# A change to a kernel

A Trainium2 kernel in Tile for eight cores. Each change is traced through the code before it is run; then its result is given, and at the end why.

## The inputs

From the reference program:

~~~python
kernel_name = 'mk_seq_postln_d1_jaxref_r4_2e2900'
~~~

The reference program's inputs, by name, type and shape, before any split over the cores:

~~~text
L0_attn_x: bfloat16 [8, 512, 256]
L0_attn_w_q: bfloat16 [256, 256]
L0_attn_b_q: bfloat16 [256]
L0_attn_w_k: bfloat16 [256, 256]
L0_attn_b_k: bfloat16 [256]
L0_attn_w_v: bfloat16 [256, 256]
L0_attn_b_v: bfloat16 [256]
L0_attn_w_o: bfloat16 [256, 256]
L0_attn_b_o: bfloat16 [256]
L0_ffn_router_w: bfloat16 [7, 256]
L0_ffn_routing_bias: bfloat16 [7]
L0_ffn_sw1: bfloat16 [704, 256]
L0_ffn_sw2: bfloat16 [256, 704]
L0_ffn_sw3: bfloat16 [704, 256]
L0_ffn_ew1: bfloat16 [7, 704, 256]
L0_ffn_ew2: bfloat16 [7, 256, 704]
L0_ffn_ew3: bfloat16 [7, 704, 256]
~~~

## The kernel

This version passes the check below. Lines that stand in the diff are not repeated here, as marked.

~~~python
# ... lines 1 to 4 stand in the diff
I32 = mybir.dt.int32
# ... lines 6 to 11 stand in the diff
def kernel(tc, ins, outs):
    nc = tc.nc
    out = outs[0][:]
    ins = {k: v[:] for k, v in ins.items()}
    P = 128
    NE = 7
# ... lines 18 to 24 stand in the diff
        tc.psum_pool(name="one", bufs=4) as onep,
    ):
        def big(dtype=F32):
            return bigp.tile([P, 1024], F32, name="big")
        def one(dtype=F32):
            n = 512 if dtype == F32 else 1024
            return onep.tile([P, n], dtype, name="one")
        xn = cp.tile([P, 4, 256], BF16, name="xn")
        wq = cp.tile([P, 2, 256], BF16, name="wq")
        wk = cp.tile([P, 2, 256], BF16, name="wk")
        wv = cp.tile([P, 2, 256], BF16, name="wv")
        wo = cp.tile([P, 2, 256], BF16, name="wo")
        bqk = cp.tile([P, 4], BF16, name="bqk")
        bvb = cp.tile([P, 256], BF16, name="bvb")
# ... lines 39 to 84 stand in the diff
        mskq = cp.tile([P, 2], F32, name="mskq")
# ... lines 86 to 105 stand in the diff
        for k in range(2):
# ... lines 107 to 184 stand in the diff
            nc.vector.bn_stats(out=st[:], in_=src)
# ... lines 186 to 297 stand in the diff
            nc.tensor.matmul(ps[:, t * P:(t + 1) * P], lhsT=slot[:, t:t + 1].to_broadcast([P, P]), rhs=identf[:],
                             start=True, stop=True)
# ... lines 300 to 325 stand in the diff
                for jj in range(3):
                    j = half * 3 + jj
                    for w in range(2):
# ... lines 329 to 357 stand in the diff
~~~

## The check

Each version is built for the chip and then run in the instruction-level simulator with its race detector on. The run must end, and the outputs must be finite and agree with the reference within bounds. A version can fail by a data race, a semaphore race, a deadlock, NaN or inf, wrong values, a read of memory that it has not written, or a refusal by the build. The simulator fills memory that was never written with NaN and refuses most reads of bytes that still belong to an earlier tile. Tile gives a tile its slot at its first write; tiles of one tag take their slots in the order in which the code first writes them, while other ready work may be reordered; a deadlock over slots is found when the kernel is built.

## Change 1, to the kernel above

~~~diff
--- before.py
+++ after.py
@@ -1,4 +1,6 @@
+from contextlib import ExitStack
 from concourse import bass, mybir
+from concourse.libnrt import PhysicalAddress, get_dma_mask_from_physical, logical_to_physical_core_id
 AX = ("core_a", "core_b", "hbm")
 F32 = mybir.dt.float32
 BF16 = mybir.dt.bfloat16
@@ -6,6 +8,7 @@
 ACT = mybir.ActivationFunctionType
 ALU = mybir.AluOpType
 X = mybir.AxisListType.X
+ET = mybir.EngineType
 GROUPS = [list(range(8))]
 def input_shard_spec():
     return {"L0_attn_x": (AX, None, None)}
@@ -18,7 +21,6 @@
     x_d = ins["L0_attn_x"]
     with (
         tc.sbuf_pool(name="const", bufs=1) as cp,
-        tc.sbuf_pool(name="alias", bufs=1) as ap_,
         tc.sbuf_pool(name="work", bufs=2) as wp,
         tc.sbuf_pool(name="pt", bufs=4) as ptp,
         tc.psum_pool(name="big", bufs=2) as bigp,
@@ -39,46 +41,51 @@
         bob = cp.tile([P, 256], BF16, name="bob")
         rwn = cp.tile([NE, 256], BF16, name="rwn")
         rbb = cp.tile([P, NE], BF16, name="rbb")
-        wnA = ap_.tile([P, 8192], BF16, name="A")
-        wn = [wnA[0:88, i * 2048:(i + 1) * 2048].rearrange("p (j c) -> p j c", j=8) for i in range(4)]
-        wn1, wn3 = wn[0:2], wn[2:4]
-        wn2 = [cp.tile([P, 2, 768], BF16, name=f"wn2_{i}") for i in range(2)]
+        wn1 = cp.tile([88, 8, 256], BF16, name="wn1")
+        wn3 = cp.tile([88, 8, 256], BF16, name="wn3")
+        wn2 = cp.tile([P, 2, 768], BF16, name="wn2")
+        nc.vector.memset(wn2[:, :, 704:768], 0.0)
         nc.sync.dma_start(out=xn[:], in_=x_d[0].rearrange("(t p) c -> p t c", p=P))
+        nc.scalar.dma_start(out=wk[:], in_=ins["L0_attn_w_k"].rearrange("(k p) n -> p k n", p=P))
         nc.scalar.dma_start(out=wq[:], in_=ins["L0_attn_w_q"].rearrange("(k p) n -> p k n", p=P))
-        nc.scalar.dma_start(out=wk[:], in_=ins["L0_attn_w_k"].rearrange("(k p) n -> p k n", p=P))
-        nc.gpsimd.dma_start(out=bqk[:, 0:2], in_=ins["L0_attn_b_q"].rearrange("(m p) -> p m", p=P))
-        nc.gpsimd.dma_start(out=bqk[:, 2:4], in_=ins["L0_attn_b_k"].rearrange("(m p) -> p m", p=P))
+        nc.sync.dma_start(out=bqk[:, 0:2], in_=ins["L0_attn_b_q"].rearrange("(m p) -> p m", p=P))
+        nc.sync.dma_start(out=bqk[:, 2:4], in_=ins["L0_attn_b_k"].rearrange("(m p) -> p m", p=P))
         pid = nc.sync.partition_id()
         ex = ((7 - pid) * 7) // 8
-        def one_of(name):
-            return ins[name][bass.ds(ex, 1)].rearrange("o a b -> (o a) b")
-        for i in range(2):
-            nc.vector.memset(wn2[i][:, :, 704:768], 0.0)
-        for i, (n1, n3, n2) in enumerate((
-                (one_of("L0_ffn_ew1"), one_of("L0_ffn_ew3"), one_of("L0_ffn_ew2")),
-                (ins["L0_ffn_sw1"], ins["L0_ffn_sw3"], ins["L0_ffn_sw2"]))):
-            nc.sync.dma_start(out=wn1[i], in_=n1.rearrange("(j p) c -> p j c", p=88))
-            nc.sync.dma_start(out=wn3[i], in_=n3.rearrange("(j p) c -> p j c", p=88))
-            nc.sync.dma_start(out=wn2[i][:, :, 0:704], in_=n2.rearrange("(k p) i -> p k i", p=P))
+        def load_ffn(n1, n3, n2):
+            nc.sync.dma_start(out=wn1[:], in_=n1.rearrange("(j p) c -> p j c", p=88))
+            nc.sync.dma_start(out=wn3[:], in_=n3.rearrange("(j p) c -> p j c", p=88))
+            nc.sync.dma_start(out=wn2[:, :, 0:704], in_=n2.rearrange("(k p) i -> p k i", p=P))
+        with tc.If(pid == 7) as cmp:
+            load_ffn(ins["L0_ffn_sw1"], ins["L0_ffn_sw3"], ins["L0_ffn_sw2"])
+        with cmp.Else():
+            load_ffn(*(ins[k][bass.ds(ex, 1)].rearrange("o a b -> (o a) b")
+                       for k in ("L0_ffn_ew1", "L0_ffn_ew3", "L0_ffn_ew2")))
         nc.scalar.dma_start(out=wv[:], in_=ins["L0_attn_w_v"].rearrange("(k p) n -> p k n", p=P))
         nc.scalar.dma_start(out=wo[:], in_=ins["L0_attn_w_o"].rearrange("(k p) n -> p k n", p=P))
+        es = ExitStack()
+        es.enter_context(tc.manual_schedule(engines={ET.PE, ET.Activation, ET.DVE, ET.Pool}))
+        ident = cp.tile([P, P], BF16, name="ident")
+        nc.vector.memset(ident[:], 1.0)
+        nc.gpsimd.affine_select(out=ident[:], in_=ident[:], pattern=[[1, P]], compare_op=ALU.is_equal,
+                                fill=0.0, base=0, channel_multiplier=-1)
+        pidx = cp.tile([P, 1], I32, name="pidx")
+        nc.gpsimd.iota(pidx[:], pattern=[[0, 1]], base=0, channel_multiplier=1)
         nc.gpsimd.dma_start(out=bvb[:], in_=ins["L0_attn_b_v"].partition_broadcast(P))
         nc.gpsimd.dma_start(out=bob[:], in_=ins["L0_attn_b_o"].partition_broadcast(P))
         nc.gpsimd.dma_start(out=rwn[:], in_=ins["L0_ffn_router_w"])
         nc.gpsimd.dma_start(out=rbb[:], in_=ins["L0_ffn_routing_bias"].partition_broadcast(P))
-        ident = cp.tile([P, P], BF16, name="ident")
-        nc.vector.memset(ident[:], 1.0)
-        nc.gpsimd.affine_select(out=ident[:], in_=ident[:], pattern=[[1, P]], compare_op=ALU.is_equal,
-                                fill=0.0, base=0, channel_multiplier=-1)
         identf = cp.tile([P, P], F32, name="identf")
         nc.vector.tensor_copy(out=identf[:], in_=ident[:])
         ones = cp.tile([P, P], BF16, name="ones")
         nc.vector.memset(ones[:], 1.0)
+        mhalf = cp.tile([P, 1], F32, name="mhalf")
+        nc.vector.memset(mhalf[:], -0.5)
+        vaug = cp.tile([P, 4, 16, 17], BF16, name="vaug")
+        nc.vector.memset(vaug[:], 1.0)
         ut = cp.tile([P, P], BF16, name="ut")
         nc.gpsimd.affine_select(out=ut[:], in_=ones[:], pattern=[[1, P]], compare_op=ALU.is_gt,
                                 fill=0.0, base=0, channel_multiplier=-1)
-        pidx = cp.tile([P, 1], I32, name="pidx")
-        nc.gpsimd.iota(pidx[:], pattern=[[0, 1]], base=0, channel_multiplier=1)
         podd_i = cp.tile([P, 1], I32, name="podd_i")
         nc.vector.tensor_scalar(out=podd_i[:], in0=pidx[:], scalar1=4, scalar2=1,
                                 op0=ALU.arith_shift_right, op1=ALU.bitwise_and)
@@ -86,20 +93,14 @@
         nc.vector.tensor_scalar(out=mskq[:, 1:2], in0=podd_i[:], scalar1=0.25, scalar2=None, op0=ALU.mult)
         nc.vector.tensor_scalar(out=mskq[:, 0:1], in0=mskq[:, 1:2], scalar1=-1.0, scalar2=0.25,
                                 op0=ALU.mult, op1=ALU.add)
-        iota7 = cp.tile([P, 4, NE], F32, name="iota7")
-        nc.gpsimd.iota(iota7[:], pattern=[[0, 4], [1, NE]], base=0, channel_multiplier=0,
-                       allow_small_or_imprecise_dtypes=True)
-        iota7k = cp.tile([P, 4, NE], F32, name="iota7k")
-        nc.gpsimd.iota(iota7k[:], pattern=[[0, 4], [1024, NE]], base=0, channel_multiplier=0,
-                       allow_small_or_imprecise_dtypes=True)
-        islot = cp.tile([P, NE, P], F32, name="islot")
-        nc.gpsimd.iota(islot[:], pattern=[[1024, NE], [1, P]], base=0, channel_multiplier=0,
-                       allow_small_or_imprecise_dtypes=True)
-        pslot = cp.tile([P, NE], F32, name="pslot")
-        nc.gpsimd.iota(pslot[:], pattern=[[1024, NE]], base=0, channel_multiplier=1,
-                       allow_small_or_imprecise_dtypes=True)
-        mhalf = cp.tile([P, 1], F32, name="mhalf")
-        nc.vector.memset(mhalf[:], -0.5)
+        def iota_f(name, shape, pattern, base=0, cm=0):
+            t = cp.tile(shape, F32, name=name)
+            nc.gpsimd.iota(t[:], pattern=pattern, base=base, channel_multiplier=cm, allow_small_or_imprecise_dtypes=True)
+            return t
+        rev7 = iota_f("rev7", [P, NE], [[-1, NE]], base=NE)
+        iota7k = iota_f("iota7k", [P, NE], [[1024, NE]])
+        pslot = iota_f("pslot", [P, NE], [[1024, NE]], cm=1)
+        islot = iota_f("islot", [P, NE, P], [[1024, NE], [1, P]])
         bqkf = cp.tile([P, 4], F32, name="bqkf")
         nc.vector.tensor_copy(out=bqkf[:], in_=bqk[:])
         xT = cp.tile([P, 2, 512], BF16, name="xT")
@@ -107,78 +108,67 @@
             ps = one(BF16)
             for t in range(4):
                 nc.tensor.transpose(ps[:, t * P:(t + 1) * P], xn[:, t, k * P:(k + 1) * P], ident[:])
-            nc.scalar.copy(xT[:, k, :], ps[:, 0:512])
+            (nc.scalar.copy if k else nc.vector.tensor_copy)(xT[:, k, :], ps[:, 0:512])
         qeo = cp.tile([P, 2, 2, 512], BF16, name="qeo")
         kT = cp.tile([P, 2, 512], BF16, name="kT")
-        for m in range(2):
+        def k_proj(m):
             ps = one()
             for k in range(2):
                 nc.tensor.matmul(ps[:], lhsT=wk[:, k, m * P:(m + 1) * P], rhs=xT[:, k, :], start=k == 0, stop=k == 1)
             nc.scalar.activation(kT[:, m, :], ps[:], ACT.Identity, bias=bqkf[:, 2 + m:3 + m])
+        def q_proj(m):
             ps = one()
             for k in range(2):
                 nc.tensor.matmul(ps[:], lhsT=wq[:, k, m * P:(m + 1) * P], rhs=xT[:, k, :], start=k == 0, stop=k == 1)
             for par in range(2):
                 nc.vector.tensor_scalar(out=qeo[:, m, par, :], in0=ps[:], scalar1=bqkf[:, m:m + 1],
                                         scalar2=mskq[:, par:par + 1], op0=ALU.add, op1=ALU.mult)
-        vaug = cp.tile([P, 4, 16, 17], BF16, name="vaug")
-        nc.vector.memset(vaug[:], 1.0)
-        for t in range(4):
+        def v_proj(t):
             ps = one()
             for k in range(2):
                 nc.tensor.matmul(ps[:, 0:256], lhsT=xT[:, k, t * P:(t + 1) * P], rhs=wv[:, k, :], start=k == 0, stop=k == 1)
             nc.vector.tensor_tensor(out=vaug[:, t, :, 0:16], in0=ps[:, 0:256].rearrange("p (h d) -> p h d", d=16),
                                     in1=bvb[:].rearrange("p (h d) -> p h d", d=16), op=ALU.add)
         xb = cp.tile([P, 4, 256], F32, name="xb")
-        for t in range(4):
+        def xb_add(t):
             nc.gpsimd.tensor_tensor(out=xb[:, t, :], in0=xn[:, t, :], in1=bob[:], op=ALU.add)
         rwT = cp.tile([P, 2, NE], F32, name="rwT")
-        ps = one(BF16)
-        for k in range(2):
-            nc.tensor.transpose(ps[:, k * 8:k * 8 + NE], rwn[:, k * P:(k + 1) * P], ident[0:NE, 0:NE])
-        nc.vector.tensor_copy(out=rwT[:], in_=ps[:, 0:16].rearrange("p (k e) -> p k e", k=2)[:, :, 0:NE])
+        def rw_transpose():
+            ps = one(BF16)
+            for k in range(2):
+                nc.tensor.transpose(ps[:, k * 8:k * 8 + NE], rwn[:, k * P:(k + 1) * P], ident[0:NE, 0:NE])
+            nc.vector.tensor_copy(out=rwT[:], in_=ps[:, 0:16].rearrange("p (k e) -> p k e", k=2)[:, :, 0:NE])
         WN = (1408, 1408, 1536)
         stg = [cp.tile([P, n], BF16, name=f"stg{i}") for i, n in enumerate(WN)]
-        wall = [cp.tile([P, 8, n], BF16, name=f"wall{i}") for i, n in enumerate(WN)]
-        wsh = [cp.tile([P, n + 64], BF16, name=f"wsh{i}") for i, n in enumerate(WN)]
-        def w13_transpose(dst, wn):
-            for k in range(2):
-                ps = one(BF16)
-                for j in range(8):
-                    nc.tensor.transpose(ps[:, j * 88:(j + 1) * 88], wn[:, j, k * P:(k + 1) * P], ident[0:88, 0:88])
-                nc.vector.tensor_copy(out=dst[:, k * 704:(k + 1) * 704], in_=ps[:, 0:704])
-        def w2_transpose(dst, wn):
-            dv = dst[:, 0:1536].rearrange("p (j c) -> p j c", j=6)
-            for k in range(2):
-                ps = one(BF16)
-                for j in range(6):
-                    nc.tensor.transpose(ps[:, j * P:(j + 1) * P], wn[:, k, j * P:(j + 1) * P], ident[:])
-                nc.vector.tensor_copy(out=dv[:, :, k * P:(k + 1) * P],
-                                      in_=ps[:, 0:768].rearrange("p (j c) -> p j c", j=6))
-        w13_transpose(stg[0], wn1[0])
-        w13_transpose(stg[1], wn3[0])
-        w2_transpose(stg[2], wn2[0])
-        with tc.collective(replica_groups=GROUPS, shared_outs=[w[:] for w in wall], sems=3) as cc:
-            for g in range(3):
-                cc.remote_dma_broadcast_einops(wall[g][:], stg[g][:], remote_sem=cc.sems[g], repeat="R p f -> S p R f")
-            for g in range(3):
-                cc.wait_inc(cc.sems[g], 16, acquire=[wall[g][:]])
+        wall = [cp.tile([P, 8, n] if i == 2 else [P, 8 * n + 64], BF16, name=f"wall{i}") for i, n in enumerate(WN)]
+        wdst = [wall[0][:, 0:8 * 1408].rearrange("p (r f) -> p r f", r=8),
+                wall[1][:, 0:8 * 1408].rearrange("p (r f) -> p r f", r=8), wall[2][:]]
+        def w13_transpose(g, wn, k):
+            ps = one(BF16)
+            for j in range(8):
+                nc.tensor.transpose(ps[:, j * 88:(j + 1) * 88], wn[:, j, k * P:(k + 1) * P], ident[0:88, 0:88])
+            nc.vector.tensor_copy(out=stg[g][:, k * 704:(k + 1) * 704], in_=ps[:, 0:704])
+        def w2_transpose(k):
+            ps = one(BF16)
+            for j in range(6):
+                nc.tensor.transpose(ps[:, j * P:(j + 1) * P], wn2[:, k, j * P:(j + 1) * P], ident[:])
+            nc.vector.tensor_copy(out=stg[2][:].rearrange("p (j c) -> p j c", j=6)[:, :, k * P:(k + 1) * P],
+                                  in_=ps[:, 0:768].rearrange("p (j c) -> p j c", j=6))
         for i in range(2):
-            nc.vector.memset(wsh[i][:, 1408:1472], 0.0)
-        w13_transpose(wsh[0], wn1[1])
-        w13_transpose(wsh[1], wn3[1])
-        w2_transpose(wsh[2], wn2[1])
+            nc.vector.memset(wall[i][:, 8 * 1408:], 0.0)
+        ccs = ExitStack()
+        cc = ccs.enter_context(tc.collective(replica_groups=GROUPS, shared_outs=wdst, sems=3))
+        def send_w(g):
+            cc.remote_dma_broadcast_einops(wdst[g], stg[g][:], remote_sem=cc.sems[g], repeat="R p f -> S p R f")
         def wup(e, w, k, j):
-            src = wsh[w][:] if e == 0 else wall[w][:].rearrange("p r f -> p (r f)")
-            o = (0 if e == 0 else (7 - e) * 1408) + k * 704 + j * P
-            return src[:, o:o + P]
+            o = (7 - e) * 1408 + k * 704 + j * P
+            return wall[w][:, o:o + P]
         def wdn(e, j):
-            return wsh[2][:, j * 256:(j + 1) * 256] if e == 0 else wall[2][:, 7 - e, j * 256:(j + 1) * 256]
+            return wall[2][:, 7 - e, j * 256:(j + 1) * 256]
         x1 = cp.tile([P, 4, 256], F32, name="x1")
         x1b = cp.tile([P, 4, 256], BF16, name="x1b")
         x1T = cp.tile([P, 2, 512], BF16, name="x1T")
-        lgs = cp.tile([P, 4, NE], F32, name="lgs")
-        def layernorm(dst, src):
+        def ln_stats(src):
             st = wp.tile([P, 6], F32, name="st")
             mv = wp.tile([P, 2], F32, name="mv")
             rs = wp.tile([P, 1], F32, name="rs")
@@ -186,112 +176,200 @@
             nc.vector.bn_aggr(out=mv[:], in_=st[:])
             nc.vector.tensor_scalar(out=rs[:], in0=mv[:, 1:2], scalar1=1e-5, scalar2=None, op0=ALU.add)
             nc.gpsimd.tensor_tensor(out=rs[:], in0=rs[:], in1=mhalf[:], op=ALU.pow)
+            return mv, rs
+        def ln_norm(dst, src, stats):
+            mv, rs = stats
             nc.vector.tensor_scalar(out=dst, in0=src, scalar1=mv[:, 0:1], scalar2=rs[:], op0=ALU.subtract, op1=ALU.mult)
+        groups = []
         for si in (3, 2, 1, 0):
+            for m in range(2):
+                for pars in (((0,), (1,)) if si >= 2 else ((0, 1),)):
+                    for jp in range(2):
+                        groups.append((si, m, pars, jp))
+        def scores(g):
+            si, m, pars, jp = g
             n = (si + 1) * P
-            av = one()
-            for m in range(2):
-                for par in range(2):
-                    for jp in range(2):
-                        sc = big()
-                        for b in range(2):
-                            j = jp * 2 + b
-                            for ti in range(si + 1):
-                                nc.tensor.matmul(sc[:, b * 512 + ti * P:b * 512 + (ti + 1) * P],
-                                                 lhsT=kT[32 * j:32 * j + 32, m, ti * P:(ti + 1) * P],
-                                                 rhs=qeo[32 * j:32 * j + 32, m, par, si * P:(si + 1) * P],
-                                                 start=True, stop=True)
-                        pT = ptp.tile([P, 2, 512], BF16, name="pT")
-                        nc.scalar.activation(pT[:, :, 0:n], sc[:].rearrange("p (b n) -> p b n", b=2)[:, :, 0:n], ACT.Exp)
-                        nc.gpsimd.affine_select(out=pT[:, :, si * P:n], in_=pT[:, :, si * P:n],
-                                                pattern=[[0, 2], [1, P]], compare_op=ALU.is_ge, fill=0.0,
-                                                base=0, channel_multiplier=-1)
-                        for b in range(2):
-                            h = m * 8 + (jp * 2 + b) * 2 + par
-                            for ti in range(si + 1):
-                                nc.tensor.matmul(av[:, h * 17:(h + 1) * 17], lhsT=pT[:, b, ti * P:(ti + 1) * P],
-                                                 rhs=vaug[:, ti, h, :], start=ti == 0, stop=ti == si)
-            avv = av[:, 0:272].rearrange("p (h d) -> p h d", d=17)
-            rec = wp.tile([P, 16], F32, name="rec")
-            nc.vector.reciprocal(out=rec[:], in_=avv[:, :, 16])
-            o = wp.tile([P, 256], BF16, name="o")
-            nc.vector.tensor_tensor(out=o[:].rearrange("p (h d) -> p h d", d=16), in0=avv[:, :, 0:16],
-                                    in1=rec[:].unsqueeze(2).to_broadcast([P, 16, 16]), op=ALU.mult)
-            ps = one(BF16)
+            nb = n * len(pars)
+            sc = big()
+            for q, par in enumerate(pars):
+                for ti in range(si + 1):
+                    for b in range(2):
+                        j = jp * 2 + b
+                        o = b * 512 + q * n + ti * P
+                        nc.tensor.matmul(sc[:, o:o + P], lhsT=kT[32 * j:32 * j + 32, m, ti * P:(ti + 1) * P],
+                                         rhs=qeo[32 * j:32 * j + 32, m, par, si * P:(si + 1) * P], start=True, stop=True)
+            pT = ptp.tile([P, 2, 512], BF16, name="pT")
+            nc.scalar.activation(pT[:, :, 0:nb], sc[:].rearrange("p (b n) -> p b n", b=2)[:, :, 0:nb], ACT.Exp)
+            for q in range(len(pars)):
+                d = pT[:, :, q * n + si * P:(q + 1) * n]
+                nc.gpsimd.affine_select(out=d, in_=d, pattern=[[0, 2], [1, P]], compare_op=ALU.is_ge, fill=0.0,
+                                        base=0, channel_multiplier=-1)
+            return pT
+        def attn_v(g, pT, av):
+            si, m, pars, jp = g
+            n = (si + 1) * P
+            for q, par in enumerate(pars):
+                for b in range(2):
+                    h = m * 8 + (jp * 2 + b) * 2 + par
+                    for ti in range(si + 1):
+                        nc.tensor.matmul(av[:, h * 17:(h + 1) * 17], lhsT=pT[:, b, q * n + ti * P:q * n + (ti + 1) * P],
+                                         rhs=vaug[:, ti, h, :], start=ti == 0, stop=ti == si)
+        oh = cp.tile([P, 4, NE], BF16, name="oh")
+        pm = cp.tile([P, 4], F32, name="pm")
+        slot = cp.tile([P, 4], F32, name="slot")
+        pf = cp.tile([P, 4, NE * P], BF16, name="pf")
+        ORDER = (3, 2, 1, 0)
+        def tail_steps(si, av):
+            st = {}
+            def s0():
+                avv = av[:, 0:272].rearrange("p (h d) -> p h d", d=17)
+                rec = wp.tile([P, 16], F32, name="rec")
+                nc.vector.reciprocal(out=rec[:], in_=avv[:, :, 16])
+                st["o"] = o = wp.tile([P, 256], BF16, name="o")
+                nc.vector.tensor_tensor(out=o[:].rearrange("p (h d) -> p h d", d=16), in0=avv[:, :, 0:16],
+                                        in1=rec[:].unsqueeze(2).to_broadcast([P, 16, 16]), op=ALU.mult)
+            def s1():
+                ps = one(BF16)
+                for k in range(2):
+                    nc.tensor.transpose(ps[:, k * P:(k + 1) * P], st["o"][:, k * P:(k + 1) * P], ident[:])
+                st["oT"] = oT = wp.tile([P, 256], BF16, name="oT")
+                nc.vector.tensor_copy(out=oT[:], in_=ps[:, 0:256])
+            def s2():
+                ps = one()
+                for k in range(2):
+                    nc.tensor.matmul(ps[:, 0:256], lhsT=st["oT"][:, k * P:(k + 1) * P], rhs=wo[:, k, :], start=k == 0, stop=k == 1)
+                r = wp.tile([P, 256], F32, name="r")
+                nc.vector.tensor_tensor(out=r[:], in0=ps[:, 0:256], in1=xb[:, si, :], op=ALU.add)
+                st["r"], st["ln"] = r, ln_stats(r[:])
+            def s3():
+                ln_norm(x1[:, si, :], st["r"][:], st["ln"])
+                nc.gpsimd.tensor_copy(out=x1b[:, si, :], in_=x1[:, si, :])
+            def s4():
+                ps = one()
+                for k in range(2):
+                    nc.tensor.transpose(ps[:, k * P:(k + 1) * P], x1[:, si, k * P:(k + 1) * P], identf[:])
+                st["xTf"] = xTf = wp.tile([P, 256], F32, name="xTf")
+                nc.vector.tensor_copy(out=xTf[:], in_=ps[:, 0:256])
+                nc.scalar.copy(x1T[:, :, si * P:(si + 1) * P], ps[:, 0:256].rearrange("p (k t) -> p k t", k=2))
+            def s5():
+                ps = one()
+                for k in range(2):
+                    nc.tensor.matmul(ps[:, 0:NE], lhsT=st["xTf"][:, k * P:(k + 1) * P], rhs=rwT[:, k, :], start=k == 0, stop=k == 1)
+                lg = wp.tile([P, NE], F32, name="lg")
+                nc.vector.tensor_tensor(out=lg[:], in0=ps[:, 0:NE], in1=rbb[:], op=ALU.add)
+                nc.vector.tensor_scalar(out=lg[:], in0=lg[:], scalar1=-50.0, scalar2=50.0, op0=ALU.max, op1=ALU.min)
+                st["pr"] = pr = wp.tile([P, NE], F32, name="pr")
+                nc.scalar.activation(pr[:], lg[:], ACT.Exp, scale=-1.0)
+            def s6():
+                pr = st["pr"]
+                nc.vector.tensor_scalar(out=pr[:], in0=pr[:], scalar1=1.0, scalar2=None, op0=ALU.add)
+                nc.vector.reciprocal(out=pr[:], in_=pr[:])
+                nc.vector.tensor_reduce(out=pm[:, si:si + 1], in_=pr[:], axis=X, op=ALU.max)
+                key = wp.tile([P, NE], F32, name="key")
+                nc.vector.scalar_tensor_tensor(out=key[:], in0=pr[:], scalar=pm[:, si:si + 1], in1=rev7[:],
+                                               op0=ALU.is_ge, op1=ALU.mult)
+                kmax = wp.tile([P, 1], F32, name="kmax")
+                nc.vector.tensor_reduce(out=kmax[:], in_=key[:], axis=X, op=ALU.max)
+                nc.vector.tensor_scalar(out=oh[:, si, :], in0=rev7[:], scalar1=kmax[:], scalar2=None, op0=ALU.is_equal)
+            def s7():
+                ps = one()
+                for t2 in ORDER[:ORDER.index(si)]:
+                    nc.tensor.matmul(ps[:, 0:NE], lhsT=ones[:], rhs=oh[:, t2, :], start=t2 == 3, stop=False)
+                nc.tensor.matmul(ps[:, 0:NE], lhsT=ut[:], rhs=oh[:, si, :], start=si == 3, stop=True)
+                sv = wp.tile([P, NE], F32, name="sv")
+                nc.vector.tensor_tensor(out=sv[:], in0=ps[:, 0:NE], in1=iota7k[:], op=ALU.add)
+                nc.vector.tensor_tensor(out=sv[:], in0=sv[:], in1=oh[:, si, :], op=ALU.mult)
+                nc.vector.tensor_reduce(out=slot[:, si:si + 1], in_=sv[:], axis=X, op=ALU.add)
+                nc.vector.tensor_scalar(out=pf[:, si, :], in0=islot[:].rearrange("p e r -> p (e r)"),
+                                        scalar1=slot[:, si:si + 1], scalar2=None, op0=ALU.is_equal)
+            return [s0, s1, s2, s3, s4, s5, s6, s7]
+        k_proj(0)
+        q_proj(0)
+        fill = [lambda t=t: v_proj(t) for t in range(4)]
+        fill += [lambda: k_proj(1), lambda: q_proj(1)]
+        for g, wn in ((0, wn1), (1, wn3)):
+            fill += [lambda g=g, wn=wn, k=k: w13_transpose(g, wn, k) for k in range(2)] + [lambda g=g: send_w(g)]
+        fill += [lambda k=k: w2_transpose(k) for k in range(2)] + [lambda: send_w(2), rw_transpose]
+        fill += [lambda t=t: xb_add(t) for t in ORDER]
+        LAG = 2
+        pend, tails, avs = {}, [], {}
+        for i in range(len(groups) + LAG):
+            if i < len(groups):
+                pend[i] = scores(groups[i])
+            due = [f for w, f in tails if w <= i]
+            tails = [(w, f) for w, f in tails if w > i]
+            for f in due:
+                f()
+            for _ in range(2 if i < 5 else 1):
+                if fill:
+                    fill.pop(0)()
+            if i >= LAG:
+                g = groups[i - LAG]
+                si = g[0]
+                if si not in avs:
+                    avs[si] = one()
+                attn_v(g, pend.pop(i - LAG), avs[si])
+                if i - LAG + 1 == len(groups) or groups[i - LAG + 1][0] != si:
+                    steps = tail_steps(si, avs[si])
+                    steps[0]()
+                    if si:
+                        tails += [(i + w, f) for w, f in zip((1, 2, 3, 4, 5, 6, 7), steps[1:])]
+                    else:
+                        last = steps[1:]
+        for w, f in tails:
+            f()
+        for g in range(3):
+            cc.wait_inc(cc.sems[g], 16, acquire=[wdst[g]])
+        ccs.close()
+        gsh = cp.tile([P, 6, 512], BF16, name="gsh")
+        def shared_up(j, c0, c1):
+            n = c1 - c0
+            hp = [one(), one()]
+            for w in range(2):
+                for k in range(2):
+                    nc.tensor.matmul(hp[w][:, 0:n], lhsT=wup(0, w, k, j), rhs=x1T[:, k, c0:c1], start=k == 0, stop=k == 1)
+            th = wp.tile([P, 512], F32, name="th")
+            nc.scalar.activation(th[:, 0:n], hp[0][:, 0:n], ACT.Tanh, scale=0.5)
+            nc.vector.scalar_tensor_tensor(out=th[:, 0:n], in0=th[:, 0:n], scalar=1.0, in1=hp[0][:, 0:n],
+                                           op0=ALU.add, op1=ALU.mult)
+            nc.vector.tensor_tensor(out=gsh[:, j, c0:c1], in0=th[:, 0:n], in1=hp[1][:, 0:n], op=ALU.mult)
+        xsp = [big(), big()]
+        def gather(t):
             for k in range(2):
-                nc.tensor.transpose(ps[:, k * P:(k + 1) * P], o[:, k * P:(k + 1) * P], ident[:])
-            oT = wp.tile([P, 256], BF16, name="oT")
-            nc.vector.tensor_copy(out=oT[:], in_=ps[:, 0:256])
-            ps = one()
-            for k in range(2):
-                nc.tensor.matmul(ps[:, 0:256], lhsT=oT[:, k * P:(k + 1) * P], rhs=wo[:, k, :], start=k == 0, stop=k == 1)
-            r = wp.tile([P, 256], F32, name="r")
-            nc.vector.tensor_tensor(out=r[:], in0=ps[:, 0:256], in1=xb[:, si, :], op=ALU.add)
-            layernorm(x1[:, si, :], r[:])
-            nc.gpsimd.tensor_copy(out=x1b[:, si, :], in_=x1[:, si, :])
-            ps = one()
-            for k in range(2):
-                nc.tensor.transpose(ps[:, k * P:(k + 1) * P], x1[:, si, k * P:(k + 1) * P], identf[:])
-            xTf = wp.tile([P, 256], F32, name="xTf")
-            nc.vector.tensor_copy(out=xTf[:], in_=ps[:, 0:256])
-            nc.vector.tensor_copy(out=x1T[:, :, si * P:(si + 1) * P], in_=ps[:, 0:256].rearrange("p (k t) -> p k t", k=2))
-            ps = one()
-            for k in range(2):
-                nc.tensor.matmul(ps[:, 0:NE], lhsT=xTf[:, k * P:(k + 1) * P], rhs=rwT[:, k, :], start=k == 0, stop=k == 1)
-            nc.vector.tensor_tensor(out=lgs[:, si, :], in0=ps[:, 0:NE], in1=rbb[:], op=ALU.add)
-        def t47(nm, dt=F32):
-            return cp.tile([P, 4, NE], dt, name=nm)
+                for h0, h1 in ((0, 512), (512, 896)):
+                    nc.tensor.matmul(xsp[k][:, h0:h1], lhsT=x1b[:, t, k * P:(k + 1) * P], rhs=pf[:, t, h0:h1],
+                                     start=t == 3, stop=t == 0)
+        gather(3)
+        last[0]()
+        gather(2)
+        last[1]()
+        shared_up(0, P, 512)
+        last[2]()
+        shared_up(1, P, 512)
+        last[3]()
+        shared_up(2, P, 512)
+        last[4]()
+        shared_up(3, P, 512)
+        last[5]()
+        last[6]()
+        shared_up(4, P, 512)
+        gather(1)
+        shared_up(5, P, 512)
+        gather(0)
+        xs = cp.tile([P, 2, NE * P], BF16, name="xs")
+        nc.vector.tensor_copy(out=xs[:, 0, :], in_=xsp[0][:, 0:896])
+        nc.scalar.copy(xs[:, 1, :], xsp[1][:, 0:896])
         def t4(nm):
             return cp.tile([P, 4], F32, name=nm)
-        nc.vector.tensor_scalar(out=lgs[:], in0=lgs[:], scalar1=-50.0, scalar2=50.0, op0=ALU.max, op1=ALU.min)
-        exl = t47("exl")
-        nc.scalar.activation(exl[:], lgs[:], ACT.Exp, scale=-1.0)
-        pr = t47("pr")
-        nc.vector.tensor_scalar(out=pr[:], in0=exl[:], scalar1=1.0, scalar2=None, op0=ALU.add)
-        nc.vector.reciprocal(out=pr[:], in_=pr[:])
-        pm = t4("pm")
-        nc.vector.tensor_reduce(out=pm[:], in_=pr[:], axis=X, op=ALU.max)
-        lt = t47("lt")
-        nc.vector.tensor_tensor(out=lt[:], in0=pr[:], in1=pm[:].unsqueeze(2).to_broadcast([P, 4, NE]), op=ALU.is_lt)
-        cand = t47("cand")
-        nc.vector.scalar_tensor_tensor(out=cand[:], in0=lt[:], scalar=64.0, in1=iota7[:], op0=ALU.mult, op1=ALU.add)
-        idx = t4("idx")
-        nc.vector.tensor_reduce(out=idx[:], in_=cand[:], axis=X, op=ALU.min)
-        oh = t47("oh", BF16)
-        nc.vector.tensor_tensor(out=oh[:], in0=iota7[:], in1=idx[:].unsqueeze(2).to_broadcast([P, 4, NE]), op=ALU.is_equal)
-        psr = one()
-        for t in range(4):
-            for t2 in range(t):
-                nc.tensor.matmul(psr[:, t * 8:t * 8 + NE], lhsT=ones[:], rhs=oh[:, t2, :], start=t2 == 0, stop=False)
-            nc.tensor.matmul(psr[:, t * 8:t * 8 + NE], lhsT=ut[:], rhs=oh[:, t, :], start=t == 0, stop=True)
-        sv = t47("sv")
-        nc.vector.tensor_tensor(out=sv[:], in0=psr[:, 0:32].rearrange("p (t e) -> p t e", e=8)[:, :, 0:NE], in1=iota7k[:], op=ALU.add)
-        nc.vector.tensor_tensor(out=sv[:], in0=sv[:], in1=oh[:], op=ALU.mult)
-        slot = t4("slot")
-        nc.vector.tensor_reduce(out=slot[:], in_=sv[:], axis=X, op=ALU.add)
-        pc = t4("pc")
+        pc, tw, itw, ca, cb = t4("pc"), t4("tw"), t4("itw"), t4("ca"), t4("cb")
+        for j in range(6):
+            shared_up(j, 0, P)
         nc.vector.tensor_scalar(out=pc[:], in0=pm[:], scalar1=1e-8, scalar2=1.0 - 1e-8, op0=ALU.max, op1=ALU.min)
-        tw = t4("tw")
         nc.vector.tensor_scalar(out=tw[:], in0=pc[:], scalar1=0.5, scalar2=1e-8, op0=ALU.add, op1=ALU.add)
         nc.vector.tensor_scalar(out=tw[:], in0=tw[:], scalar1=0.5, scalar2=2.0, op0=ALU.max, op1=ALU.min)
-        itw = t4("itw")
         nc.vector.reciprocal(out=itw[:], in_=tw[:])
-        ca = t4("ca")
-        nc.vector.tensor_scalar(out=ca[:], in0=itw[:], scalar1=0.5, scalar2=None, op0=ALU.mult)
-        cb = t4("cb")
+        nc.vector.tensor_scalar(out=ca[:], in0=itw[:], scalar1=0.25, scalar2=None, op0=ALU.mult)
         nc.vector.tensor_tensor(out=cb[:], in0=itw[:], in1=pc[:], op=ALU.mult)
-        pf = cp.tile([P, 4, NE * P], BF16, name="pf")
-        for t in range(4):
-            nc.vector.tensor_scalar(out=pf[:, t, :], in0=islot[:].rearrange("p e r -> p (e r)"), scalar1=slot[:, t:t + 1],
-                                    scalar2=None, op0=ALU.is_equal)
-        xs = cp.tile([P, 2, NE * P], BF16, name="xs")
-        for k in range(2):
-            for h0, h1 in ((0, 512), (512, 896)):
-                ps = one()
-                for t in range(4):
-                    nc.tensor.matmul(ps[:, 0:h1 - h0], lhsT=x1b[:, t, k * P:(k + 1) * P], rhs=pf[:, t, h0:h1],
-                                     start=t == 0, stop=t == 3)
-                nc.vector.tensor_copy(out=xs[:, k, h0:h1], in_=ps[:, 0:h1 - h0])
         sbc = cp.tile([P, 512], F32, name="sbc")
         ps = one()
         for t in range(4):
@@ -300,26 +378,16 @@
         nc.vector.tensor_copy(out=sbc[:], in_=ps[:])
         pb = cp.tile([P, NE, 512], BF16, name="pb")
         for e in range(NE):
-            nc.vector.tensor_scalar(out=pb[:, e, :], in0=sbc[:], scalar1=pslot[:, e:e + 1], scalar2=None, op0=ALU.is_equal)
-        gsh = cp.tile([P, 6, 512], BF16, name="gsh")
-        for j in range(6):
-            hp = big()
-            for w in range(2):
-                for k in range(2):
-                    nc.tensor.matmul(hp[:, w * 512:(w + 1) * 512], lhsT=wup(0, w, k, j), rhs=x1T[:, k, :],
-                                     start=k == 0, stop=k == 1)
-            s = wp.tile([P, 512], BF16, name="s")
-            nc.scalar.activation(s[:], hp[:, 0:512], ACT.Silu)
-            nc.vector.tensor_tensor(out=gsh[:, j, :], in0=s[:], in1=hp[:, 512:1024], op=ALU.mult)
+            nc.gpsimd.tensor_scalar(out=pb[:, e, :], in0=sbc[:], scalar1=pslot[:, e:e + 1], scalar2=None, op0=ALU.is_equal)
         sh = cp.tile([P, 4, 256], F32, name="sh")
-        for t in range(4):
+        def shared_down(t):
             ps = one()
             for j in range(6):
                 nc.tensor.matmul(ps[:, 0:256], lhsT=gsh[:, j, t * P:(t + 1) * P], rhs=wdn(0, j), start=j == 0, stop=j == 5)
             nc.vector.scalar_tensor_tensor(out=sh[:, t, :], in0=ps[:, 0:256], scalar=ca[:, t:t + 1], in1=x1[:, t, :],
                                            op0=ALU.mult, op1=ALU.add)
         ys = cp.tile([P, NE, 256], BF16, name="ys")
-        for e in range(NE):
+        def routed_up(e):
             g = wp.tile([P, 6, P], BF16, name="g")
             for half in range(2):
                 hp = big()
@@ -329,29 +397,61 @@
                         for k in range(2):
                             nc.tensor.matmul(hp[:, w * 512 + jj * P:w * 512 + (jj + 1) * P], lhsT=wup(e + 1, w, k, j),
                                              rhs=xs[:, k, e * P:(e + 1) * P], start=k == 0, stop=k == 1)
-                s = wp.tile([P, 512], BF16, name="s")
-                nc.scalar.activation(s[:, 0:384], hp[:, 0:384], ACT.Silu)
+                s = wp.tile([P, 384], BF16, name="s")
+                nc.scalar.activation(s[:], hp[:, 0:384], ACT.Silu)
                 nc.vector.tensor_tensor(out=g[:, half * 3:half * 3 + 3, :].rearrange("p j t -> p (j t)"),
-                                        in0=s[:, 0:384], in1=hp[:, 512:896], op=ALU.mult)
+                                        in0=s[:], in1=hp[:, 512:896], op=ALU.mult)
+            return g
+        def routed_down(e, g):
             ps = one()
             for j in range(6):
                 nc.tensor.matmul(ps[:, 0:256], lhsT=g[:, j, :], rhs=wdn(e + 1, j), start=j == 0, stop=j == 5)
-            nc.vector.tensor_copy(out=ys[:, e, :], in_=ps[:, 0:256])
+            nc.scalar.copy(ys[:, e, :], ps[:, 0:256])
+        gp = None
+        for e in range(NE):
+            g = routed_up(e)
+            if e < 4:
+                shared_down(3 - e)
+            if gp is not None:
+                routed_down(e - 1, gp)
+            gp = g
+        routed_down(NE - 1, gp)
         fin = cp.tile([P, 4, 256], BF16, name="fin")
-        for t in range(4):
-            ps = one()
-            for e in range(NE):
-                nc.tensor.matmul(ps[:, 0:256], lhsT=pb[:, e, t * P:(t + 1) * P], rhs=ys[:, e, :], start=e == 0, stop=e == NE - 1)
-            r2 = wp.tile([P, 256], F32, name="r2")
-            nc.vector.scalar_tensor_tensor(out=r2[:], in0=ps[:, 0:256], scalar=cb[:, t:t + 1], in1=sh[:, t, :],
-                                           op0=ALU.mult, op1=ALU.add)
-            layernorm(fin[:, t, :], r2[:])
-        every = ap_.tile([P, 8192], BF16, name="A")[:].rearrange("p (r f) -> p r f", r=8)
-        with tc.collective(replica_groups=GROUPS, shared_outs=[every], sems=1) as cc:
-            cc.remote_dma_broadcast_einops(every, fin[:].rearrange("p t c -> p (t c)"), remote_sem=cc.sems[0],
-                                           repeat="R p f -> S p R f")
-            cc.wait_inc(cc.sems[0], 16, acquire=[every])
-        of = out.rearrange("b (t p) c -> p b t c", p=P)
-        for r0, eng in ((0, nc.sync), (4, nc.scalar)):
-            for r in range(r0, r0 + 4):
-                eng.dma_start(out=of[:, r], in_=every[:, r, :].rearrange("p (t c) -> p t c", t=4))
+        every = cp.tile([P, 4, 8, 256], BF16, name="every")
+        with tc.collective(replica_groups=GROUPS, shared_outs=[every[:]], sems=4) as co:
+            def send(t):
+                for arm in tc.SwitchCoreId([ET.Pool], n=256):
+                    rank = arm.logical % 8
+                    if rank == 0:
+                        if t == 0:
+                            co.wait_entry_barrier(synchronizes=[])
+                        co.wait_inc(co.sems[t], 7 * 4, acquire=[every[:, t]])
+                        continue
+                    src = arm.pa.phys
+                    dst = logical_to_physical_core_id(arm.logical - rank, arm.node_id_4 & 1, trn_type="TRN2")
+                    mask = get_dma_mask_from_physical(src, dst)
+                    engs = [b for b in range(16) if mask >> b & 1]
+                    pa = PhysicalAddress.from_phys(dst)
+                    co.remote_dma(every[:, t, rank, :], fin[:, t, :], remote_sem=co.sems[t], pid=pa.pnc, routing_id=pa.rid,
+                                  dma_engine_mask=sum(1 << b for b in engs[:4]))
+            prev = None
+            for t in range(4):
+                ps = one()
+                for e in range(NE):
+                    nc.tensor.matmul(ps[:, 0:256], lhsT=pb[:, e, t * P:(t + 1) * P], rhs=ys[:, e, :], start=e == 0, stop=e == NE - 1)
+                r2 = wp.tile([P, 256], F32, name="r2")
+                nc.vector.scalar_tensor_tensor(out=r2[:], in0=ps[:, 0:256], scalar=cb[:, t:t + 1], in1=sh[:, t, :],
+                                               op0=ALU.mult, op1=ALU.add)
+                ln = ln_stats(r2[:])
+                if prev is not None:
+                    ln_norm(fin[:, t - 1, :], *prev)
+                    send(t - 1)
+                prev = (r2[:], ln)
+            ln_norm(fin[:, 3, :], *prev)
+            send(3)
+        es.close()
+        of = out.rearrange("b (t p) c -> p t b c", p=P)
+        with tc.If(pid == 0):
+            for t in range(4):
+                nc.sync.dma_start(out=of[:, t, 0], in_=fin[:, t, :])
+                nc.sync.dma_start(out=of[:, t, 1:8], in_=every[:, t, 1:8, :])
~~~

### Trace

**Step 1. The hunks, in order.**
- Imports and `ET`: names only; `ap_` pool gone.
- Loads: `wn1`, `wn3`, `wn2` become single tiles loaded under `tc.If(pid == 7)`/`Else`; the bias loads move to sync.
- `manual_schedule` now covers PE, Activation, DVE and Pool; constants are reordered; `iota_f` builds `rev7`, `iota7k`, `pslot`, `islot`.
- Projections, `xb_add`, `rw_transpose` and the weight transposes become functions.
- `wall[0]` and `wall[1]` gain 64 padding columns; the shared expert joins the broadcast as row 7; `wdst` views; `send_w`; waits moved later.
- Attention: 24 groups, `scores`/`attn_v` with LAG 2, a `fill` list, and `tail_steps` s0 to s7 per `si`.
- Shared up-projection and gather are interleaved; `xsp` holds both `big` slots; tanh replaces Silu for the shared part, with `ca` at 0.25.
- `pb` moves to Pool; `routed_up`/`routed_down` are staggered.
- Output: each core sends `fin` to rank 0 of its group, with four semaphores; only pid 0 stores.

**Step 2. Weight ownership.** `ex = ((7 - pid) * 7) // 8`: pid 0 gives 49//8 = 6, pid 1 gives 42//8 = 5, pid 6 gives 7//8 = 0. pid 7 takes the shared weights. `wup` uses row `7 - e`, where e = 0 is shared (row 7) and e = 7 is expert 6 (row 0). Rows and owners agree.

**Step 3. Does the last `wup` slice overrun?** For e = 0, k = 1, j = 5: o = 7·1408 + 704 + 640 = 11200, ending at 11328. The tile has 8·1408 + 64 = 11328 columns, and `memset(wall[i][:, 8 * 1408:], 0.0)` writes the final 64. For the other rows the slice runs into the next 64 weights, which are finite, and `memset(wn2[:, :, 704:768], 0.0)` makes the matching down rows zero. Inside the bounds and written.

**Step 4. Group timetable.** For si = 3 and 2, `pars` has two entries, so 2·2·2 = 8 groups each: indices 0–7 and 8–15. For si = 1 and 0 there are 4 each: 16–19 and 20–23. `range(len(groups) + LAG)` gives 26 trips. The end test `groups[i - LAG + 1][0] != si` holds for si = 3 when i − 1 = 8, at i = 9. Then `steps[0]()` runs, and the rest are filed at i + 1 to i + 7: s1 at 10, s2 at 11, s3 at 12, s4 at 13, s5 at 14, s6 at 15, s7 at 16. si = 2 ends at i = 17, si = 1 at 21, si = 0 at 25.

**Step 5. Fill timetable.** Indices: 0–3 `v_proj`; 4 `k_proj(1)`; 5 `q_proj(1)`; 6, 7 `w13_transpose` g = 0; 8 `send_w(0)`; 9, 10 g = 1; 11 `send_w(1)`; 12, 13 `w2_transpose`; 14 `send_w(2)`; 15 `rw_transpose`; 16–19 `xb_add` for t = 3, 2, 1, 0. With `range(2 if i < 5 else 1)`, trips 0–4 take indices 0–9. Trip 5 takes 10, trip 9 takes 14, trip 10 takes 15, trip 11 takes 16, trip 14 takes 19.

**Step 6. Consumers against that timetable.**
- `vaug`: first `attn_v` at i = 2; `v_proj(3)` at i = 1. Ready.
- `kT[:, 1]` and `qeo[:, 1]`: the first m = 1 group is index 4, at i = 4; both are filled at i = 2. Ready.
- `rwT`: read by s5 at i = 14, filled at i = 10. Ready.
- `xb[:, 3]`: read by s2 at i = 11, filled at i = 11. Same trip, so the order inside the trip decides.

**Step 7. Which comes first in trip 11?** The loop body runs `scores` if any, then `due = [f for w, f in tails if w <= i]` with `for f in due: f()`, and only afterwards `fill.pop(0)()`. So s2 of si = 3 is issued first: `nc.vector.tensor_tensor(out=r[:], in0=ps[:, 0:256], in1=xb[:, si, :], op=ALU.add)` with si = 3. `xb_add(3)`, the only writer of `xb[:, 3, :]`, is issued after it. Could something else have written `xb`? The tile is created by `xb = cp.tile([P, 4, 256], F32, name="xb")`; no memset follows, and the former straight loop `for t in range(4)` over `xb` is now only a `def`. At this point no slice of `xb` has been written at all, since `xb_add(2)`, (1) and (0) come at trips 12 to 14.

**Step 8. Could the scheduler put the add ahead of the read?** Dependencies come from traced access order: the later write of `xb[:, 3]` follows an earlier read, so it must wait for that read. DVE and Pool are also both named in `manual_schedule`. The read therefore precedes the write on every schedule. With bytes never written, the simulator holds NaN there, and the read itself is of unwritten memory. It is also a read of a tile that has had no first write, hence no slot yet. The build might object in that form; the cause is the same.

**Step 9. The count rechecked.** Each g contributes two transposes and one send, so 6 entries; 4 + 2 + 6 + 2 + 1 + 1 = 16 precede `xb_add(3)`. Ten are taken by the end of trip 4 and six more in trips 5–10. Index 16 does fall in trip 11, after the due list. For si = 2, s2 is at i = 19, after `xb_add(2)` at 12, so only the first tail is hit.

**Step 10. Remaining places, briefly.** PSUM totals 2·2 + 4 = 8 banks, exactly the eight the Trainium skill gives per partition. `xsp` takes both `big` slots until the `xs` copies, and `shared_up` uses only `one`, so no slot is asked for in between. Each `xsp` bank carries one group, started at t = 3 and stopped at t = 0, with gathers issued 3, 2, 1, 0. s7's prefix reads only `oh` columns of earlier `ORDER` entries: si = 1's s7 is flushed after si = 2's at i = 24. Pool's `pb` reads `sbc` and `pslot`, both SBUF. The receive wait of 7·4 matches seven senders at four engines each; the helper's mask is not visible, so that is not settled further.

**Step 11. Weighing.** The fault met first, and certain on every schedule, is the read of `xb[:, 3, :]` by s2 at trip 11, ahead of its only writer. The forecast is a read of memory never written. A build objection to the unwritten tile or a NaN report are the lesser alternatives.

Verdict before the run: it reads memory that it has not written, or goes out of bounds (chance of passing: 4 in 100).

### Result

The version read memory that it had not written, or went out of bounds.

~~~text
concourse.bass_interp.WorkerFailure: Worker process crashed during simulation: 1 (exit code 1), 2 (exit code 1), 3 (exit code 1), 5 (exit code 1), 6 (exit code 1), 8 (exit code 1)
Worker 1 raised RuntimeError: Attempt to read data for sbuf tensor xb_190 (id: 36) accessed memory that's uninitialized
(The other workers' errors are in this exception's `raised`, and on stderr.)
~~~

## Why change 1 failed

Another version passed the same check. Against the failing version:

~~~diff
--- before.py
+++ after.py
@@ -287,6 +287,8 @@
         q_proj(0)
         fill = [lambda t=t: v_proj(t) for t in range(4)]
         fill += [lambda: k_proj(1), lambda: q_proj(1)]
+        for t in ORDER:
+            xb_add(t)
         for g, wn in ((0, wn1), (1, wn3)):
             fill += [lambda g=g, wn=wn, k=k: w13_transpose(g, wn, k) for k in range(2)] + [lambda g=g: send_w(g)]
         fill += [lambda k=k: w2_transpose(k) for k in range(2)] + [lambda: send_w(2), rw_transpose]
@@ -303,6 +305,8 @@
             for _ in range(2 if i < 5 else 1):
                 if fill:
                     fill.pop(0)()
+            if i == 6:
+                rw_transpose()
             if i >= LAG:
                 g = groups[i - LAG]
                 si = g[0]
~~~

The message names the tile: an uninitialized read of `xb_190`, raised by Worker 1; the other workers' errors are not shown. The rule is in the code: each loop trip runs `for f in due:` before `fill.pop(0)()`.

In `fill`, 4 + 2 + 6 + 2 + 1 + 1 = 16 entries precede `xb_add(3)`. Trips 0 to 4 pop ten and trips 5 to 10 pop six, so `xb_add(3)` is popped in trip 11. The si = 3 tail is filed at i = 9, so s2 is due at 11 and issues first, with `in1=xb[:, si, :]`. No other line writes `xb`, so its slice has no writer before the read. The message does not name the instruction, but s2 holds the only read of `xb`, and only its si = 3 call is issued ahead of its slice's writer.

The first hunk, `for t in ORDER:` / `xb_add(t)`, issues all four adds before the loop, which is a cure. The entries left in `fill` write the same values again. The second hunk repeats `rw_transpose` at i = 6, although `rwT` was already written at 10 before s5 at 14, so it does not bear on this fault.

In the first kernel, `for t in range(4):` ran the adds before attention. A run on the chip should give wrong values too: the code adds whatever bytes that SBUF slice then holds into the residual (not run).

The trace in hindsight. Steps 4, 5 and 7 decided it: s2 due at trip 11, `xb_add(3)` popped in the same trip, and the due list ahead of the pop. Recounting confirms 16 entries, ten plus six pops, si = 2's s2 at 19, the last slice 11200 to 11328, and 8 PSUM banks.

Step 1 is false in "each core sends `fin` to rank 0": the arm with `rank == 0` ends in `continue`, so seven cores send, as step 10 has it. Its "the bias loads move to sync" holds only for the two `bqk` loads, since `bvb`, `bob` and `rbb` still load on gpsimd; and the weight transposes did not become functions, since `w13_transpose` and `w2_transpose` already were.

The result settles step 8's doubt: the build accepted the unwritten tile, and the simulator refused the read. Step 10's engine mask rests on helper code that is not printed. No second fault was named.

To carry over. When straight-line writes become queued closures run between attention steps, count the trip that pops each writer and the trip that runs its reader; on a tie, read which list the loop body runs first.
